# A change to a kernel

A Trainium2 kernel in raw Bass. Each change is traced through the code before it is run; then its result is given, and at the end why.

## The inputs

From the reference program:

~~~python
kernel_name = 'mk_metaformer_d1_conv_nchw256_r2_0886f8'
~~~

The reference program's inputs, by name, type and shape:

~~~text
x: float32 [16, 128, 32, 32]
L0_conv_w_qkv: float32 [768, 128]
L0_conv_w_out: float32 [128, 256]
L0_conv_b_out: float32 [128]
L0_ffn_Wr: float32 [128, 8]
L0_ffn_br: float32 [8]
L0_ffn_W1: float32 [8, 128, 128]
L0_ffn_b1: float32 [8, 128]
L0_ffn_g1: float32 [8, 128]
L0_ffn_be1: float32 [8, 128]
L0_ffn_m1: float32 [8, 128]
L0_ffn_v1: float32 [8, 128]
L0_ffn_W2: float32 [8, 128, 128]
L0_ffn_b2: float32 [8, 128]
L0_ffn_g2: float32 [8, 128]
L0_ffn_be2: float32 [8, 128]
L0_ffn_m2: float32 [8, 128]
L0_ffn_v2: float32 [8, 128]
L0_ffn_Wo: float32 [8, 128, 128]
L0_ffn_bo: float32 [8, 128]
~~~

## The kernel

This version passes the check below. Parts that the changes do not touch are left out, as marked.

~~~python
from contextlib import ExitStack
import numpy as np
import concourse.bass as bass
from concourse import mybir
F32 = mybir.dt.float32
F32R = mybir.dt.float32r
ALU = mybir.AluOpType
ACT = mybir.ActivationFunctionType
AX = mybir.AxisListType
IMAGES, C, SIDE = 16, 128, 32
PIXELS = SIDE * SIDE
CHUNKS = PIXELS // 128
HEADS, HEAD_DIM = 8, 32
LATENT = HEADS * HEAD_DIM
EXPERTS, HIDDEN = 8, 128
BANK = 512
LN_C_EPS, LN_T_EPS, BN_EPS = 1e-6, 1e-5, 1e-3
G1, V1, B1, M1, BE1, G2, V2, B2, M2, BE2 = range(10)
S1, T1, S2 = range(3)
MINUS_HALF, BN_EPS_K, ONE_C = range(3)
CONSTANTS = {MINUS_HALF: -0.5, BN_EPS_K: BN_EPS, ONE_C: 1.0 / C}
TWO_MEAN, DIFFERENCE, SQUARES, BETWEEN, MINUS_MEAN, WITHIN, VARIANCE, RSTD, SHIFT = range(9)
def wait(engine, semaphore, count):
    if not isinstance(count, int) or count > 0:
        engine.wait_ge(semaphore, count)
def at(t, n):
    return isinstance(t, int) and t == n
def metaformer_kernel(nc, x, w_qkv, w_out, b_out, Wr, br, W1, W2, Wo, small, bo, ident_in, heads_in, out):
    SLOTS = IMAGES * EXPERTS
    L3_LAG = 3
    SPREAD = 2
    BRIDGED = 4
    x1_dram = nc.dram_tensor("x1_scratch", [IMAGES, C, PIXELS], F32, kind="Internal").ap()
    xn2_dram = nc.dram_tensor("xn2_scratch", [IMAGES, C, PIXELS], F32, kind="Internal").ap()
    route_dram = nc.dram_tensor("route_scratch", [EXPERTS, PIXELS], F32, kind="Internal").ap()
    with ExitStack() as ctx:
        def sb(name, shape, dt=F32):
            return ctx.enter_context(nc.sbuf_tensor(name, shape, dt))
        def sem(name):
            return ctx.enter_context(nc.semaphore(name))
        psum = ctx.enter_context(nc.psum_tensor("psum", [128, 8, BANK], F32))
        def banks(first, n):
            return psum[:, first:first + n, :].rearrange("p b n -> p (b n)")
        w_hi = sb("w_hi", [128, 3, EXPERTS, 128], F32R)
        w_lo = sb("w_lo", [128, 3, EXPERTS, 128], F32R)
        ident = sb("ident", [128, 128])
        t2 = sb("t2", [HIDDEN, EXPERTS])
        bo_sb = sb("bo_sb", [EXPERTS, C])
        wr_sb = sb("wr_sb", [C, EXPERTS])
        br_sb = sb("br_sb", [128, EXPERTS])
        feat = sb("feat", [128, CHUNKS, C])
        route_all = sb("route_all", [128, EXPERTS, PIXELS])
        def as_tokens(n):
            return route_all[:, n].rearrange("p (n c) -> p n c", n=CHUNKS)
# ... lines 55 to 62 left out
        w_raw = sb("w_raw", [128, 3, EXPERTS, 128])
# ... lines 64 to 71 left out
        const = sb("const", [128, len(CONSTANTS), CHUNKS])
        x_in = [route_all[:, p] for p in (6, 7)]
        x_res = [sb(f"x_res{p}", [C, PIXELS]) for p in range(2)]
        xnT = [as_tokens(n) for n in (4, 5)]
        xn_hi = [sb(f"xn_hi{p}", [C, PIXELS], F32R) for p in range(2)]
        xn_lo = [sb(f"xn_lo{p}", [C, PIXELS], F32R) for p in range(2)]
# ... lines 78 to 92 left out
        p_tok, p_chan, p_k, p_e, p_g = banks(0, 2), banks(2, 2), banks(4, 2), banks(6, 1), banks(7, 1)
# ... lines 94 to 101 left out
        const_set = sem("const_set")
        wT_done, wk_hi_done, wT_moved = sem("wT_done"), sem("wk_hi_done"), sem("wT_moved")
        bn_step, cols_done, bcast_done, scaled = sem("bn_step"), sem("cols_done"), sem("bcast_done"), sem("scaled")
        shift_done, w1_shifted, w_hi_done, w_split = sem("shift_done"), sem("w1_shifted"), sem("w_hi_done"), sem("w_split")
        k_done, ctx_done, tx_done, y_done = sem("k_done"), sem("ctx_done"), sem("tx_done"), sem("y_done")
        m_done, mx_done, e_done, g_done = sem("m_done"), sem("mx_done"), sem("e_done"), sem("g_done")
# ... lines 108 to 122 left out
        def rounds(engine, step):
            def valid(t):
                return dict(s=t + 2 < IMAGES, a=0 <= t + 1 < IMAGES, b=0 <= t < IMAGES, c=0 <= t - 1 < IMAGES,
                            f=0 <= t - 2 < IMAGES, d=0 <= t - 3 < IMAGES)
            for t in range(-2, 5):
                step(t, t % 2, **valid(t))
            with engine.Fori(0, (IMAGES - 8) // 2) as i:
                for t in (5, 6):
                    step(2 * i + t, t % 2, s=True, a=True, b=True, c=True, f=True, d=True)
            for t in range(IMAGES - 3, IMAGES):
                step(t, t % 2, **valid(t))
        def x1_tokens(image):
            return xT if at(image, IMAGES - 1) else x1T
        def norm1_split(image):
            return 5 if at(image, 0) else 0
        def norm2_split(image):
            return 5 if isinstance(image, int) and image >= IMAGES - 3 else 3
        def last_round(step, t):
            step(t, t % 2, s=False, a=False, b=False, c=t == IMAGES, f=t <= IMAGES + 1, d=True)
# ... lines 142 to 149 left out
        routeT = sb("routeT", [EXPERTS, PIXELS])
        bias_out = x1T[:].rearrange("p n c -> p (n c)")
        xs_in = [sb(f"xs_in{p}", [C, PIXELS]) for p in range(2)]
        xs_hi = [sb(f"xs_hi{p}", [C, PIXELS], F32R) for p in range(2)]
        xs_lo = [sb(f"xs_lo{p}", [C, PIXELS], F32R) for p in range(2)]
        h1_hi = [sb(f"h1_hi{p}", [HIDDEN, PIXELS], F32R) for p in range(2)]
        h1_lo = [sb(f"h1_lo{p}", [HIDDEN, PIXELS], F32R) for p in range(2)]
        h2 = [sb(f"h2_{p}", [HIDDEN, PIXELS]) for p in range(2)]
        h2w = [w_raw[:, p].rearrange("p e h -> p (e h)") for p in range(2)]
        h2_hi = [sb(f"h2_hi{p}", [HIDDEN, PIXELS], F32R) for p in range(2)]
        h2_lo = [sb(f"h2_lo{p}", [HIDDEN, PIXELS], F32R) for p in range(2)]
        y_out = sb("y_out", [C, PIXELS])
        feat_most = y_out
        z1, z2, y = [banks(4, 2), banks(6, 2)], banks(0, 2), banks(2, 2)
        xs_loaded = [sem(f"xs_loaded{p}") for p in range(2)]
        route_stored = sem("route_stored")
        route_loaded = [sem(f"route_loaded{e}") for e in range(EXPERTS)]
# ... lines 167 to 170 left out
        spread, spread_moved = sem("spread"), [sem(f"spread_moved{e}") for e in range(2)]
        bias_done, bias_moved, feat_most_moved = sem("bias_done"), sem("bias_moved"), sem("feat_most_moved")
        l1_done, l2_done, l3_done = sem("l1_done"), sem("l2_done"), sem("l3_done")
        h1_hi_done, h1_lo_done, h2_done = sem("h1_hi_done"), sem("h1_lo_done"), sem("h2_done")
        h2w_done, h2_hi_done, h2_lo_done = sem("h2w_done"), sem("h2_hi_done"), sem("h2_lo_done")
        y_out_moved, last_done = sem("y_out_moved"), sem("last_done")
        xs_hi_done, xs_lo_done, x1_biased, out_done = sem("xs_hi_done"), sem("xs_lo_done"), sem("x1_biased"), sem("out_done")
        def slots(engine, slot):
            period = 2 * EXPERTS
            first = L3_LAG + EXPERTS
            for s in range(BRIDGED, first):
                slot(s, s, s // EXPERTS)
            trips = (SLOTS - first) // period
            with engine.Fori(0, trips) as i:
                for k in range(first, first + period):
                    slot(period * i + k, k % period, 2 * i + k // EXPERTS)
            for s in range(first + trips * period, SLOTS + L3_LAG):
                slot(s, s % period, s // EXPERTS)
        def exists(s):
            return not isinstance(s, int) or 0 <= s < SLOTS
# ... lines 191 to 206 left out
            def step(t, p, s, a, b, c, f, d):
                q = 1 - p
                if not isinstance(t, int) or -1 <= t < IMAGES - 3:
                    sp.wait_ge(tx_done, t + 2)
                    sp.dma_start(x_in[q], x[t + 3]).then_inc(in_loaded[q], 16)
                if at(t, IMAGES - 2):
                    for r in range(2):
                        sp.wait_ge(xn2_stored[r], 16)
                        sp.dma_start(xs_in[r][:], xn2_dram[r]).then_inc(xs_loaded[r], 16)
                if b:
                    if not isinstance(t, int) or t >= 2:
                        sp.wait_ge(x1t_done, t - 1)
                        sp.wait_ge(x1_stored[p], 8 * t - 8 * p)
                    sp.dma_start(x_res[p][:], x[t]).then_inc(res_loaded[p], 16)
                if d:
                    sp.wait_ge(xn2_moved, t - 2)
                    sp.dma_start(xn2_dram[t - 3], xn2[q][:]).then_inc(xn2_stored[q], 16)
                if c:
                    sp.wait_ge(x1_done, t)
                    sp.dma_start(x1_dram[t - 1], x_res[q][:]).then_inc(x1_stored[q], 16)
# ... lines 227 to 239 left out
            def load(b, p):
                sp.wait_ge(xs_lo_done, b - 1)
                sp.wait_ge(xs_hi_done, b - 1)
                sp.dma_start(xs_in[p][:], xn2_dram[b]).then_inc(xs_loaded[p], 16)
                sp.wait_ge(out_done, b - 1)
                sp.dma_start(out[b - 2], x_res[p][:]).then_inc(out_stored[p], 16)
                sp.wait_ge(out_stored[p], 8 * b - 8 * p)
                sp.dma_start(x_res[p][:], x1_dram[b]).then_inc(x1_loaded[p], 16)
# ... lines 248 to 260 left out
        def _(pe):
            pe.wait_ge(ident_loaded, 16)
            def step(t, p, s, a, b, c, f, d):
# ... lines 264 to 267 left out
                    shift_weights()
                if c:
                    pe.wait_ge(g_moved, t)
                    for j in range(2):
                        half = slice(128 * j, 128 * (j + 1))
                        mm = pe.matmul(p_g[:, 256 + 128 * j:256 + 128 * (j + 1)], wvT[:, half], gT[:, half], start=True, stop=True)
                    mm.then_inc(ctx_done, 1)
                if f:
                    pe.wait_ge(x1_done, t - 1)
# ... lines 277 to 296 left out
                if c:
                    pe.wait_ge(y_moved, t)
                    for j in range(2):
                        mm = pe.matmul(p_g[:, 256:384], wqkv_sb[:, j, :], y_sb[:, j, :], start=j == 0, stop=j == 1)
                    mm.then_inc(m_done, 1)
                if b:
                    turn_e(t, 0, 0)
                if s:
                    pe.wait_ge(in_loaded[p], 8 * t + (24 if p else 32))
                    if f:
                        pe.wait_ge(copy2_done, t - 1)
# ... lines 308 to 347 left out
            def spread_scales(dst, col):
                for e in range(EXPERTS):
                    mm = pe.transpose(dst[:, 128 * e:128 * (e + 1)], cols[:, col, e:e + 1].to_broadcast([128, 128]), ident[:])
                mm.then_inc(bcast_done, 1)
            def shift_weights():
                pe.wait_ge(scaled, 2)
                for e in range(EXPERTS):
                    pe.matmul(p_late[:, 128 * e:128 * (e + 1)], minus_mean[:], w_raw[:, 0, e, :], start=True, stop=False)
                    mm = pe.matmul(p_late[:, 128 * e:128 * (e + 1)], cols[:, T1, e:e + 1].to_broadcast([128, 128]), ident[:],
                                   start=False, stop=True)
                mm.then_inc(shift_done, 1)
            def turn(dst, chunk):
                return turn_part(dst, 128, chunk)
            def turn_part(dst, rows, chunk):
                for n in range(CHUNKS):
                    mm = pe.transpose(dst[0:rows, 128 * n:128 * (n + 1)], chunk(n), ident[:])
                return mm
            def k_half(t, p, j):
                half = slice(128 * j, 128 * (j + 1))
                if j == 0:
                    pe.wait_ge(xn_lo_done, t + 1)
                wait(pe, exp_done, 2 * t + j)
                for n in range(2):
                    px = slice(BANK * n, BANK * (n + 1))
                    for w, xs in ((wkT_hi, xn_hi), (wkT_lo, xn_hi), (wkT_hi, xn_lo)):
                        mm = pe.matmul(p_k[:, px], w[:, half], xs[p][:, px],
                                       start=w is wkT_hi and xs is xn_hi, stop=xs is xn_lo)
                    mm.then_inc(k_done, 1)
            def turn_e(t, j, h):
                if h == 0:
                    pe.wait_ge(exp_done, 2 * t + j + 1)
                if isinstance(t, int) and t == j == h == 0:
                    pe.wait_ge(w1_shifted, 1)
                wait(pe, e_moved, 4 * t + 2 * j + h)
                for n in range(4):
                    chunk = 4 * h + n
                    mm = pe.transpose(p_e[:, 128 * n:128 * (n + 1)], ek[j][:, 128 * chunk:128 * (chunk + 1)], ident[:])
                mm.then_inc(e_done, 1)
            def add_g(t, p, j, h):
                pe.wait_ge(e_moved, 4 * t + 2 * j + h + 1)
                for n in range(4):
                    chunk = 4 * h + n
                    mm = pe.matmul(p_g[:, 128 * j:128 * (j + 1)], xnT[p][:, chunk, :], ekT[j][:, chunk, :],
                                   start=chunk == 0, stop=chunk == CHUNKS - 1)
                if (j, h) == (1, 1):
                    mm.then_inc(g_done, 1)
            def layer(dst, which, e, hi, lo, first, last):
                for w, part in ((w_hi, hi), (w_lo, hi), (w_hi, lo)):
                    for n in range(2):
                        px = slice(BANK * n, BANK * (n + 1))
                        mm = pe.matmul(dst[:, px], w[:, which, e, :], part[:, px],
                                       start=first and w is w_hi and part is hi, stop=last and part is lo, skip_group_check=True)
                return mm
            def layer1(s, k, image):
                e, p = k % EXPERTS, k // EXPERTS
                if e == 0:
                    pe.wait_ge(xs_lo_done, image + 1)
                wait(pe, h1_lo_done, s - 1)
                layer(z1[k % 2], 0, e, xs_hi[p], xs_lo[p], True, True).then_inc(l1_done, 1)
            def layer2(s, k):
                pe.wait_ge(h1_lo_done, s + 1)
                wait(pe, h2_done, s)
                layer(z2, 1, k % EXPERTS, h1_hi[k % 2], h1_lo[k % 2], True, True).then_inc(l2_done, 1)
            def layer3(s, k, image):
                e, r = (k - L3_LAG) % EXPERTS, (k - L3_LAG) % 2
                pe.wait_ge(h2_lo_done, s - L3_LAG + 1)
                if e == 0:
                    wait(pe, y_out_moved, image)
                if isinstance(s, int) and s == SLOTS - 1 + L3_LAG:
                    for n in range(2):
                        px = slice(BANK * n, BANK * (n + 1))
                        for w, part in ((w_hi, h2_hi), (w_lo, h2_hi), (w_hi, h2_lo)):
                            mm = pe.matmul(y[:, px], w[:, 2, e, :], part[r][:, px], start=False, stop=part is h2_lo,
                                           skip_group_check=True)
                        mm.then_inc(l3_done, 1)
                else:
                    layer(y, 2, e, h2_hi[r], h2_lo[r], e == 0, e == EXPERTS - 1).then_inc(l3_done, 1)
# ... lines 425 to 439 left out
            for n in range(CHUNKS):
                mm = pe.matmul(z1[0][:, EXPERTS * n:EXPERTS * (n + 1)], featT[:, 128 * n:128 * (n + 1)], wr_sb[:], start=True, stop=True)
            mm.then_inc(logits_done, 1)
            layer1(3, 3, 0)
            pe.wait_ge(xn2_moved, IMAGES)
            pe.wait_ge(route_done, 1)
            turn_part(y, EXPERTS, lambda n: route[:, n, :]).then_inc(routeT_done, 1)
            turn(z1[0], lambda n: route[:, n, 0:1].to_broadcast([128, 128])).then_inc(spread, 1)
            pe.wait_ge(routeT_moved, 1)
            turn(y, lambda n: route[:, n, 1:2].to_broadcast([128, 128])).then_inc(spread, 1)
            pe.wait_ge(h2_done, 2)
            for n in range(2):
                mm = pe.matmul(z2[:, BANK * n:BANK * (n + 1)], bo_sb[:], routeT[:, BANK * n:BANK * (n + 1)], start=True, stop=True)
            mm.then_inc(bias_done, 1)
            pe.wait_ge(spread_moved[1], 1)
            layer3(3, 3, 0)
            pe.wait_ge(bias_moved, 1)
            layer2(2, 2)
            pe.wait_ge(spread_moved[0], 1)
            def slot(s, k, image):
                if exists(s):
                    layer1(s, k, image)
                if exists(s - 1):
                    layer2(s - 1, k - 1)
                if exists(s - L3_LAG):
                    layer3(s, k, image)
            slots(pe, slot)
        @block.scalar
        def _(act):
            def expert_weights_high(k):
                nc.scalar.copy(w_hi[:, k].rearrange("p e h -> p (e h)"),
                               w_raw[:, k].rearrange("p e h -> p (e h)")).then_inc(w_hi_done, 1)
            def step(t, p, s, a, b, c, f, d):
                q = 1 - p
                if at(t, -1):
                    act.wait_ge(expert_w, 6 * 16)
                    expert_weights_high(2)
                if at(t, 0):
                    act.wait_ge(scaled, 2)
                    expert_weights_high(1)
                if c:
                    act.wait_ge(g_done, t)
                    wait(act, ctx_done, t - 1)
                    nc.scalar.copy(gT[:], p_g[:, 0:LATENT]).then_inc(g_moved, 1)
                if b:
                    exp_half(t, p, 0)
                if at(t, 0):
                    act.wait_ge(w1_shifted, 1)
                    expert_weights_high(0)
                if f:
                    act.wait_ge(x1t_done, t - 1)
                    if x1_tokens(t - 2) is x1T:
                        wait(act, norm2_first, t - 2)
                        wait(act, norm2_last, t - 2)
                    else:
                        act.wait_ge(norm1_done, IMAGES)
                    nc.scalar.copy(x1_tokens(t - 2)[:], p_tok).then_inc(copy2_done, 1)
                if d:
                    act.wait_ge(xn2t_done, t - 2)
                    if not isinstance(t, int) or t >= 5:
                        act.wait_ge(xn2_stored[q], 8 * t - 24 - 8 * q)
                    nc.scalar.activation(xn2[q][:], p_chan, ACT.Copy, bias=1.0).then_inc(xn2_moved, 1)
                if c:
                    act.wait_ge(m_done, t)
                    wait(act, mx_done, t - 1)
                    nc.scalar.copy(mT_hi[:], p_g[:, 256:384]).then_inc(m_hi_done, 1)
                if b:
                    move_e(t, 0, 0)
                    exp_half(t, p, 1)
                if s:
                    act.wait_ge(tx_done, t + 3)
                    wait(act, norm1_done, t + 2)
                    if at(t, -1):
                        act.wait_ge(norm1_first, 1)
                    nc.scalar.copy(xT[:], p_tok).then_inc(copy1_done, 1)
                if at(t, -2):
                    act.wait_ge(wT_done, 1)
                    nc.scalar.copy(wkT_hi[:], p_chan[:, 0:LATENT]).then_inc(wk_hi_done, 1)
                if at(t, IMAGES - 1):
                    act.wait_ge(xs_loaded[0], 16)
                    nc.scalar.copy(xs_hi[0][:], xs_in[0][:]).then_inc(xs_hi_done, 1)
                if b:
                    move_e(t, 0, 1)
                    move_e(t, 1, 0)
                if a:
                    act.wait_ge(xnt_done, t + 2)
                    wait(act, mx_done, t)
                    nc.scalar.copy(xn_hi[q][:], p_chan).then_inc(xn_hi_done, 1)
                if b:
                    move_e(t, 1, 1)
            def move_e(t, j, h):
                act.wait_ge(e_done, 4 * t + 2 * j + h + 1)
                wait(act, g_done, t)
                nc.scalar.copy(ekT[j][:, 4 * h:4 * h + 4, :].rearrange("p n d -> p (n d)"), p_e).then_inc(e_moved, 1)
            def exp_half(t, p, j):
                act.wait_ge(negmax_done, 2 * t + j + 1)
                wait(act, e_done, 4 * t + 2 * j - 2)
                if j == 0:
                    wait(act, rsum_done, t - 1)
                nc.scalar.activation(ek[j], p_k, ACT.Exp, bias=negmax[:, j:j + 1],
                                     accum_out=sums[p][:, j:j + 1]).then_inc(exp_done, 1)
            def h1_high(s, k):
                r = k % 2
                act.wait_ge(l1_done, s + 1)
                wait(act, l2_done, s - 1)
                nc.scalar.activation(h1_hi[r][:], z1[r], ACT.Relu).then_inc(h1_hi_done, 1)
            def hidden2(s, k):
                r, e = k % 2, k % EXPERTS
                act.wait_ge(l2_done, s + 1)
                wait(act, h2w_done, s - 1)
                nc.scalar.activation(h2[r][:], z2, ACT.Relu, bias=t2[:, e:e + 1]).then_inc(h2_done, 1)
            def h2_high(s, k):
                r = k % 2
                act.wait_ge(h2w_done, s + 1)
                wait(act, l3_done, s - 1)
                nc.scalar.copy(h2_hi[r][:], h2w[r]).then_inc(h2_hi_done, 1)
            rounds(act, step)
            last_round(step, IMAGES)
            h1_high(0, 0)
            last_round(step, IMAGES + 1)
            h1_high(1, 1)
            hidden2(0, 0)
            act.wait_ge(turned, 1)
            nc.scalar.mul(feat_most[:], p_chan, 1.0 / IMAGES).then_inc(feat_most_moved, 1)
            h1_high(2, 2)
            act.wait_ge(feat_moved, 1)
            last_round(step, IMAGES + 2)
            hidden2(1, 1)
            act.wait_ge(step_done, 3)
            nc.scalar.activation(grown[:].rearrange("p n e -> p (n e)"), shifted[:].rearrange("p n e -> p (n e)"), ACT.Exp).then_inc(grown_done, 1)
            act.wait_ge(routeT_done, 1)
            nc.scalar.copy(routeT[:], y[0:EXPERTS, :]).then_inc(routeT_moved, 1)
            h2_high(0, 0)
            act.wait_ge(spread, 2)
            nc.scalar.copy(route_all[:, 1, :], y).then_inc(spread_moved[1], 1)
            act.wait_ge(bias_done, 1)
            nc.scalar.copy(bias_out, z2).then_inc(bias_moved, 1)
            nc.scalar.copy(route_all[:, 0, :], z1[0]).then_inc(spread_moved[0], 1)
            h1_high(3, 3)
            hidden2(2, 2)
            h2_high(1, 1)
            def slot(s, k, image):
                if k % EXPERTS == 3 and exists(s - EXPERTS):
                    act.wait_ge(l3_done, s - 3)
                    wait(act, out_done, image - 1)
                    nc.scalar.copy(y_out[:], y).then_inc(y_out_moved, 1)
                if exists(s):
                    h1_high(s, k)
                if exists(s - 1):
                    hidden2(s - 1, k - 1)
                if exists(s - 2):
                    h2_high(s - 2, k - 2)
                if k % EXPERTS == 4 and exists(s + EXPERTS):
                    p = 1 - k // EXPERTS
                    act.wait_ge(xs_loaded[p], 8 * image + (16 if p else 24))
                    wait(act, l1_done, s - 4)
                    nc.scalar.copy(xs_hi[p][:], xs_in[p][:]).then_inc(xs_hi_done, 1)
            slots(act, slot)
        @block.vector
        def _(dve):
            flat = [w_raw[:, k].rearrange("p e h -> p (e h)") for k in range(3)]
            def low_part(k, count):
                dve.wait_ge(w_hi_done, count)
                nc.vector.tensor_tensor(w_lo[:, k].rearrange("p e h -> p (e h)"), flat[k],
                                        w_hi[:, k].rearrange("p e h -> p (e h)").bitcast(F32), ALU.subtract).then_inc(w_split, 1)
            def step(t, p, s, a, b, c, f, d):
# ... lines 606 to 647 left out
                    ins.then_inc(y_moved, 1)
                if b:
                    head_max(t, 1)
                if f and not b:
                    halves(1, x1_tokens(t - 2), t - 2)
                if c:
                    dve.wait_ge(m_hi_done, t)
                    nc.vector.tensor_tensor(mT_lo[:], p_g[:, 256:384], mT_hi[:].bitcast(F32), ALU.subtract).then_inc(m_lo_done, 1)
                if f and b:
                    halves(1, x1_tokens(t - 2), t - 2)
# ... lines 658 to 674 left out
                    statistics(0, t + 2, LN_C_EPS)
                if at(t, 0):
                    low_part(0, 3)
                if at(t, -2):
                    dve.wait_ge(wk_hi_done, 1)
                    nc.vector.tensor_tensor(wkT_lo[:], p_chan[:, 0:LATENT], wkT_hi[:].bitcast(F32), ALU.subtract)
                    nc.vector.tensor_copy(wvT[:], p_chan[:, LATENT:2 * LATENT])
                    nc.vector.tensor_copy(woutT[:].rearrange("p j c -> p (j c)"), p_chan[:, BANK:BANK + LATENT]).then_inc(wT_moved, 1)
            def halves(k, tokens, image):
                dve.wait_ge((copy1_done, copy2_done)[k], image + 1)
                for n in range(CHUNKS):
                    ins = nc.vector.bn_stats(st[k][:, n, :], tokens[:, n, :])
                ins.then_inc(stats_done[k], 1)
            def statistics(k, image, eps):
                h, o = st[k], ln[k]
                dve.wait_ge(stats_done[k], image + 1)
                wait(dve, ln_done[k], image)
                nc.vector.tensor_tensor(o[:, TWO_MEAN], h[:, :, 1], h[:, :, 4], ALU.add)
                nc.vector.tensor_tensor(o[:, DIFFERENCE], h[:, :, 1], h[:, :, 4], ALU.subtract)
                nc.vector.tensor_tensor(o[:, SQUARES], h[:, :, 2], h[:, :, 5], ALU.add).then_inc(sums_done[k], 1)
                dve.wait_ge(sums_done[k], image + 1)
                nc.vector.scalar_tensor_tensor(out=o[:, BETWEEN], in0=o[:, DIFFERENCE], scalar=0.25, in1=o[:, DIFFERENCE],
                                               op0=ALU.mult, op1=ALU.mult)
                nc.vector.tensor_scalar(o[:, MINUS_MEAN], o[:, TWO_MEAN], -0.5, None, ALU.mult)
                nc.vector.tensor_scalar(o[:, WITHIN], o[:, SQUARES], 1.0 / C, eps, ALU.mult, ALU.add).then_inc(terms_done[k], 1)
                dve.wait_ge(terms_done[k], image + 1)
                nc.vector.tensor_tensor(o[:, VARIANCE], o[:, WITHIN], o[:, BETWEEN], ALU.add).then_inc(var_done[k], 1)
            def head_max(t, j):
                for n in range(2):
                    dve.wait_ge(k_done, 4 * t + 2 * j + n + 1)
                    nc.vector.tensor_reduce(rawmax[:, j, n:n + 1], p_k[:, BANK * n:BANK * (n + 1)], AX.X, ALU.max).then_inc(max_done, 1)
                dve.wait_ge(max_done, 4 * t + 2 * j + 2)
                wait(dve, exp_done, 2 * t + j - 1)
                nc.vector.tensor_scalar(negmax[:, j:j + 1], rawmax[:, j, 0:1], rawmax[:, j, 1:2], -1.0,
                                        ALU.max, ALU.mult).then_inc(negmax_done, 1)
            def h1_low(s, k):
                r = k % 2
                dve.wait_ge(h1_hi_done, s + 1)
                nc.vector.scalar_tensor_tensor(out=h1_lo[r][:], in0=z1[r], scalar=0.0, in1=h1_hi[r][:].bitcast(F32),
                                               op0=ALU.max, op1=ALU.subtract).then_inc(h1_lo_done, 1)
            def weigh(s, k):
                r, e = k % 2, k % EXPERTS
                dve.wait_ge(h2_done, s + 1)
                if isinstance(s, int) and s < EXPERTS:
                    dve.wait_ge(*((spread_moved[1], 1) if s == 1 else (route_loaded[s], 16)))
                wait(dve, h2_hi_done, s - 1)
                wait(dve, h2_lo_done, s - 1)
                nc.vector.tensor_tensor(h2w[r], h2[r][:], route_all[:, e, :], ALU.mult).then_inc(h2w_done, 1)
            def h2_low(s, k):
                r = k % 2
                dve.wait_ge(h2_hi_done, s + 1)
                nc.vector.tensor_tensor(h2_lo[r][:], h2w[r], h2_hi[r][:].bitcast(F32), ALU.subtract).then_inc(h2_lo_done, 1)
            rounds(dve, step)
            last_round(step, IMAGES)
            last_round(step, IMAGES + 1)
# ... lines 730 to 744 left out
            dve.wait_ge(grown_done, 1)
            nc.vector.tensor_reduce(total[:], grown[:], AX.X, ALU.add).then_inc(step_done, 1)
            dve.wait_ge(step_done, 4)
            nc.vector.reciprocal(share[:], total[:]).then_inc(step_done, 1)
            dve.wait_ge(step_done, 5)
            nc.vector.tensor_tensor(route[:], grown[:], share[:].unsqueeze(2).to_broadcast([128, CHUNKS, EXPERTS]),
                                    ALU.mult).then_inc(route_done, 1)
            dve.wait_ge(h2_done, 1)
            dve.wait_ge(spread, 1)
            nc.vector.tensor_tensor(h2w[0], h2[0][:], z1[0], ALU.mult).then_inc(h2w_done, 1)
            h2_low(0, 0)
            weigh(1, 1)
            h1_low(3, 3)
            weigh(2, 2)
            h2_low(1, 1)
            def slot(s, k, image):
                if exists(s):
                    h1_low(s, k)
                if exists(s - 1):
                    weigh(s - 1, k - 1)
                if exists(s - 2):
                    h2_low(s - 2, k - 2)
            slots(dve, slot)
            dve.wait_ge(x1_biased, IMAGES)
            for n in range(2):
                dve.wait_ge(l3_done, SLOTS + n)
                px = slice(BANK * n, BANK * (n + 1))
                nc.vector.tensor_tensor(x_res[1][:, px], y[:, px], x_res[1][:, px], ALU.add).then_inc(last_done, 1)
        @block.gpsimd
        def _(pool):
            nc.gpsimd.memset(minus_mean[:], -1.0 / 128).then_inc(const_set, 1)
            nc.gpsimd.memset(feat[:], 0.0).then_inc(const_set, 1)
            for k, value in CONSTANTS.items():
                nc.gpsimd.memset(const[:, k], value).then_inc(const_set, 1)
            pool.wait_ge(const_set, 2 + len(CONSTANTS))
            steps = [0]
            def bn(ins):
                steps[0] += 1
                ins.then_inc(bn_step, 1)
                pool.wait_ge(bn_step, steps[0])
            pool.wait_ge(small_loaded, 16)
            for k, (g, v, b, m, be, s) in enumerate(((G1, V1, B1, M1, BE1, S1), (G2, V2, B2, M2, BE2, S2))):
                bn(nc.gpsimd.tensor_tensor(bn_std[:, k], small_sb[:, v], const[:, BN_EPS_K], ALU.add))
# ... lines 788 to 793 left out
                    bn(nc.gpsimd.tensor_tensor(cols[:, T1], bn_std[:, k], const[:, ONE_C], ALU.mult))
                else:
                    nc.gpsimd.tensor_tensor(t2[:], bn_tmp[:, k], small_sb[:, be], ALU.add).then_inc(cols_done, 1)
            def statistics(k, image):
                o = ln[k]
                pool.wait_ge(var_done[k], image + 1)
                nc.gpsimd.tensor_tensor(o[:, RSTD], o[:, VARIANCE], const[:, MINUS_HALF], ALU.pow).then_inc(rstd_done[k], 1)
                pool.wait_ge(rstd_done[k], image + 1)
                nc.gpsimd.tensor_tensor(o[:, SHIFT], o[:, MINUS_MEAN], o[:, RSTD], ALU.mult).then_inc(ln_done[k], 1)
            def norm(k, dst, src, chunks, done):
                nc.gpsimd.tensor_tensor(ln_wait[:], const[:, ONE_C], const[:, ONE_C], ALU.add)
                for n in chunks:
                    ins = nc.gpsimd.tensor_scalar(dst[:, n, :], src[:, n, :], ln[k][:, RSTD, n:n + 1], ln[k][:, SHIFT, n:n + 1],
                                                  ALU.mult, ALU.add)
                ins.then_inc(done, 1)
            def split_low(b, p):
                pool.wait_ge(xs_hi_done, b + 1)
                nc.gpsimd.tensor_tensor(xs_lo[p][:], xs_in[p][:], xs_hi[p][:].bitcast(F32), ALU.subtract).then_inc(xs_lo_done, 1)
            def step(t, p, s, a, b, c, f, d):
                q = 1 - p
                if a:
                    pool.wait_ge(ln_done[0], t + 2)
                    wait(pool, g_done, t)
                    norm(0, xnT[q], xT, range(norm1_split(t + 1), CHUNKS), norm1_done)
                if d and (not isinstance(t, int) or t < IMAGES + 2):
                    pool.wait_ge(norm2_first, t - 2)
                    pool.wait_ge(norm2_last, t - 2)
                    wait(pool, feat_done, t - 3)
                    nc.gpsimd.tensor_tensor(feat[:], feat[:], xn2T[:], ALU.add).then_inc(feat_done, 1)
                if at(t, IMAGES - 1):
                    split_low(0, 0)
                if f:
                    statistics(1, t - 2)
                    pool.wait_ge(ln_done[1], t - 1)
                    wait(pool, xn2t_done, t - 2)
                    wait(pool, feat_done, t - 2)
                    norm(1, xn2T, x1_tokens(t - 2), range(norm2_split(t - 2), CHUNKS), norm2_last)
                if s:
                    wait(pool, norm1_done, t + 2)
                    statistics(0, t + 2)
            rounds(pool, step)
            def bias_x1(b, p):
                pool.wait_ge(x1_loaded[p], 8 * b + (8 if p else 16))
                nc.gpsimd.tensor_tensor(x_res[p][:], x_res[p][:], bias_out, ALU.add).then_inc(x1_biased, 1)
            def finish(b, p):
                pool.wait_ge(y_out_moved, b + 1)
                pool.wait_ge(x1_biased, b + 1)
                nc.gpsimd.tensor_tensor(x_res[p][:], y_out[:], x_res[p][:], ALU.add).then_inc(out_done, 1)
            for t in range(IMAGES, IMAGES + 3):
                last_round(step, t)
            pool.wait_ge(bias_moved, 1)
            bias_x1(0, 0)
            with pool.Fori(0, IMAGES // 2 - 1) as i:
                for p in (1, 0):
                    split_low(2 * i + (1 if p else 2), p)
                    finish(2 * i + (0 if p else 1), 1 - p)
                    bias_x1(2 * i + (1 if p else 2), p)
            split_low(IMAGES - 1, 1)
            finish(IMAGES - 2, 0)
            bias_x1(IMAGES - 1, 1)
def kernel(x, L0_conv_w_qkv, L0_conv_w_out, L0_conv_b_out, L0_ffn_Wr, L0_ffn_br, L0_ffn_W1, L0_ffn_b1, L0_ffn_g1,
           L0_ffn_be1, L0_ffn_m1, L0_ffn_v1, L0_ffn_W2, L0_ffn_b2, L0_ffn_g2, L0_ffn_be2, L0_ffn_m2, L0_ffn_v2,
           L0_ffn_Wo, L0_ffn_bo):
    import concourse.bacc as bacc
    from concourse.bass_utils import run_bass_kernel_spmd as run
    small = np.stack([np.asarray(a) for a in (
        L0_ffn_g1, L0_ffn_v1, L0_ffn_b1, L0_ffn_m1, L0_ffn_be1,
        L0_ffn_g2, L0_ffn_v2, L0_ffn_b2, L0_ffn_m2, L0_ffn_be2)]).transpose(2, 0, 1)
    arrays = {
        "x": np.asarray(x).reshape(IMAGES, C, PIXELS),
        "w_qkv": np.asarray(L0_conv_w_qkv),
        "w_out": np.asarray(L0_conv_w_out),
        "b_out": np.asarray(L0_conv_b_out).reshape(C, 1),
        "Wr": np.asarray(L0_ffn_Wr),
        "br": np.ascontiguousarray(np.broadcast_to(np.asarray(L0_ffn_br)[None, :], (128, EXPERTS))),
        "W1": np.asarray(L0_ffn_W1),
        "W2": np.asarray(L0_ffn_W2),
        "Wo": np.asarray(L0_ffn_Wo),
        "small": np.ascontiguousarray(small),
        "bo": np.asarray(L0_ffn_bo),
        "ident": np.eye(128, dtype=np.float32),
        "heads": np.kron(np.eye(128 // HEAD_DIM), np.ones((HEAD_DIM, HEAD_DIM))).astype(np.float32),
    }
    nc = bacc.Bacc("TRN2", target_bir_lowering=False, num_devices=1)
    arrays = {f"in_{name}": np.ascontiguousarray(a) for name, a in arrays.items()}
    args = [nc.dram_tensor(name, a.shape, F32, kind="ExternalInput").ap() for name, a in arrays.items()]
    out = nc.dram_tensor("out_0", [IMAGES, C, PIXELS], F32, kind="ExternalOutput").ap()
    metaformer_kernel(nc, *args, out)
    result = run(nc, [arrays], core_ids=[0]).results[0]["out_0"]
    return result.reshape(IMAGES, C, SIDE, SIDE)
~~~

## The check

Each version is built for the chip and then run in the instruction-level simulator with its race detector on. The run must end, and the outputs must be finite and agree with the reference within bounds. A version can fail by a data race, a semaphore race, a deadlock, NaN or inf, wrong values, a read of memory that it has not written, or a refusal by the build. The simulator fills memory that was never written with NaN and refuses most reads of bytes that still belong to an earlier tile. The race detector takes semaphore waits and drains, with what follows from them, as order. Queue order serves between TensorE's matmuls and transposes, except in the row-tile case below; on another engine it does not order a compute instruction's write after an earlier compute instruction's read, whatever the distance. It also counts as data races, when nothing orders them, two engines on one PSUM bank and 32-partition quadrant, reads included; two matmuls from different row tiles of one tiling mode into one bank and quadrant; and two Pool instructions in which different Q7 cores both read or both write the same 16 partitions, the cores being counted from each operand's start partition. A wait on an engine's compute instruction covers its earlier compute instructions. Most reads of SBUF or PSUM bytes last written under another tensor's name are refused, padding included.

## Change 1, to the kernel above

~~~diff
--- before.py
+++ after.py
@@ -17,8 +17,8 @@
 LN_C_EPS, LN_T_EPS, BN_EPS = 1e-6, 1e-5, 1e-3
 G1, V1, B1, M1, BE1, G2, V2, B2, M2, BE2 = range(10)
 S1, T1, S2 = range(3)
-MINUS_HALF, BN_EPS_K, ONE_C = range(3)
-CONSTANTS = {MINUS_HALF: -0.5, BN_EPS_K: BN_EPS, ONE_C: 1.0 / C}
+MINUS_HALF, BN_EPS_K, ONE_C, MINUS_ONE = range(4)
+CONSTANTS = {MINUS_HALF: -0.5, BN_EPS_K: BN_EPS, ONE_C: 1.0 / C, MINUS_ONE: -1.0}
 TWO_MEAN, DIFFERENCE, SQUARES, BETWEEN, MINUS_MEAN, WITHIN, VARIANCE, RSTD, SHIFT = range(9)
 def wait(engine, semaphore, count):
     if not isinstance(count, int) or count > 0:
@@ -27,7 +27,8 @@
     return isinstance(t, int) and t == n
 def metaformer_kernel(nc, x, w_qkv, w_out, b_out, Wr, br, W1, W2, Wo, small, bo, ident_in, heads_in, out):
     SLOTS = IMAGES * EXPERTS
-    L3_LAG = 3
+    L3_LAG = 4
+    RING = 4
     SPREAD = 2
     BRIDGED = 4
     x1_dram = nc.dram_tensor("x1_scratch", [IMAGES, C, PIXELS], F32, kind="Internal").ap()
@@ -45,7 +46,10 @@
         w_lo = sb("w_lo", [128, 3, EXPERTS, 128], F32R)
         ident = sb("ident", [128, 128])
         t2 = sb("t2", [HIDDEN, EXPERTS])
+        minus_t2 = sb("minus_t2", [HIDDEN, EXPERTS])
+        t2_diag = sb("t2_diag", [HIDDEN, EXPERTS, EXPERTS + 1])
         bo_sb = sb("bo_sb", [EXPERTS, C])
+        bo_full = sb("bo_full", [EXPERTS, C])
         wr_sb = sb("wr_sb", [C, EXPERTS])
         br_sb = sb("br_sb", [128, EXPERTS])
         feat = sb("feat", [128, CHUNKS, C])
@@ -154,12 +158,11 @@
         xs_lo = [sb(f"xs_lo{p}", [C, PIXELS], F32R) for p in range(2)]
         h1_hi = [sb(f"h1_hi{p}", [HIDDEN, PIXELS], F32R) for p in range(2)]
         h1_lo = [sb(f"h1_lo{p}", [HIDDEN, PIXELS], F32R) for p in range(2)]
-        h2 = [sb(f"h2_{p}", [HIDDEN, PIXELS]) for p in range(2)]
-        h2w = [w_raw[:, p].rearrange("p e h -> p (e h)") for p in range(2)]
-        h2_hi = [sb(f"h2_hi{p}", [HIDDEN, PIXELS], F32R) for p in range(2)]
-        h2_lo = [sb(f"h2_lo{p}", [HIDDEN, PIXELS], F32R) for p in range(2)]
-        y_out = sb("y_out", [C, PIXELS])
-        feat_most = y_out
+        z2_early = [sb(f"z2_early{p}", [HIDDEN, PIXELS]) for p in range(2)]
+        feat_most = sb("feat_most", [C, PIXELS])
+        h2w = [w_raw[:, p].rearrange("p e h -> p (e h)") for p in range(3)] + [feat_most[:]]
+        h2_hi = [sb(f"h2_hi{p}", [HIDDEN, PIXELS], F32R) for p in range(2)] + xn_hi
+        h2_lo = [sb(f"h2_lo{p}", [HIDDEN, PIXELS], F32R) for p in range(2)] + xn_lo
         z1, z2, y = [banks(4, 2), banks(6, 2)], banks(0, 2), banks(2, 2)
         xs_loaded = [sem(f"xs_loaded{p}") for p in range(2)]
         route_stored = sem("route_stored")
@@ -171,9 +174,10 @@
         spread, spread_moved = sem("spread"), [sem(f"spread_moved{e}") for e in range(2)]
         bias_done, bias_moved, feat_most_moved = sem("bias_done"), sem("bias_moved"), sem("feat_most_moved")
         l1_done, l2_done, l3_done = sem("l1_done"), sem("l2_done"), sem("l3_done")
-        h1_hi_done, h1_lo_done, h2_done = sem("h1_hi_done"), sem("h1_lo_done"), sem("h2_done")
+        h1_hi_done, h1_lo_done, z2_moved = sem("h1_hi_done"), sem("h1_lo_done"), sem("z2_moved")
+        t2_ready, wo_t2_done, bo_full_done = sem("t2_ready"), sem("wo_t2_done"), sem("bo_full_done")
         h2w_done, h2_hi_done, h2_lo_done = sem("h2w_done"), sem("h2_hi_done"), sem("h2_lo_done")
-        y_out_moved, last_done = sem("y_out_moved"), sem("last_done")
+        last_done = sem("last_done")
         xs_hi_done, xs_lo_done, x1_biased, out_done = sem("xs_hi_done"), sem("xs_lo_done"), sem("x1_biased"), sem("out_done")
         def slots(engine, slot):
             period = 2 * EXPERTS
@@ -268,6 +272,8 @@
                     shift_weights()
                 if c:
                     pe.wait_ge(g_moved, t)
+                    if at(t, 1):
+                        pe.wait_ge(bo_full_done, 1)
                     for j in range(2):
                         half = slice(128 * j, 128 * (j + 1))
                         mm = pe.matmul(p_g[:, 256 + 128 * j:256 + 128 * (j + 1)], wvT[:, half], gT[:, half], start=True, stop=True)
@@ -301,6 +307,8 @@
                     mm.then_inc(m_done, 1)
                 if b:
                     turn_e(t, 0, 0)
+                if at(t, 0):
+                    shifts_through_wo()
                 if s:
                     pe.wait_ge(in_loaded[p], 8 * t + (24 if p else 32))
                     if f:
@@ -356,6 +364,12 @@
                     mm = pe.matmul(p_late[:, 128 * e:128 * (e + 1)], cols[:, T1, e:e + 1].to_broadcast([128, 128]), ident[:],
                                    start=False, stop=True)
                 mm.then_inc(shift_done, 1)
+            def shifts_through_wo():
+                pe.wait_ge(t2_ready, 1)
+                for e in range(EXPERTS):
+                    mm = pe.matmul(p_g[0:EXPERTS, 256:384], t2_diag[:].rearrange("p e f -> p (e f)")[:, 8 * e:8 * (e + 1)],
+                                   w_raw[:, 2, e, :], start=e == 0, stop=e == EXPERTS - 1)
+                mm.then_inc(wo_t2_done, 1)
             def turn(dst, chunk):
                 return turn_part(dst, 128, chunk)
             def turn_part(dst, rows, chunk):
@@ -406,13 +420,18 @@
                 layer(z1[k % 2], 0, e, xs_hi[p], xs_lo[p], True, True).then_inc(l1_done, 1)
             def layer2(s, k):
                 pe.wait_ge(h1_lo_done, s + 1)
-                wait(pe, h2_done, s)
+                if isinstance(s, int) and s <= 2:
+                    wait(pe, z2_moved, s)
+                else:
+                    pe.wait_ge(h2w_done, s)
                 layer(z2, 1, k % EXPERTS, h1_hi[k % 2], h1_lo[k % 2], True, True).then_inc(l2_done, 1)
             def layer3(s, k, image):
-                e, r = (k - L3_LAG) % EXPERTS, (k - L3_LAG) % 2
+                e, r = (k - L3_LAG) % EXPERTS, (k - L3_LAG) % RING
                 pe.wait_ge(h2_lo_done, s - L3_LAG + 1)
-                if e == 0:
-                    wait(pe, y_out_moved, image)
+                if isinstance(s, int) and s == L3_LAG:
+                    pe.wait_ge(bias_moved, 1)
+                elif e == 0:
+                    pe.wait_ge(out_done, image)
                 if isinstance(s, int) and s == SLOTS - 1 + L3_LAG:
                     for n in range(2):
                         px = slice(BANK * n, BANK * (n + 1))
@@ -445,16 +464,13 @@
             pe.wait_ge(route_done, 1)
             turn_part(y, EXPERTS, lambda n: route[:, n, :]).then_inc(routeT_done, 1)
             turn(z1[0], lambda n: route[:, n, 0:1].to_broadcast([128, 128])).then_inc(spread, 1)
+            layer2(2, 2)
             pe.wait_ge(routeT_moved, 1)
             turn(y, lambda n: route[:, n, 1:2].to_broadcast([128, 128])).then_inc(spread, 1)
-            pe.wait_ge(h2_done, 2)
+            pe.wait_ge(spread_moved[1], 1)
             for n in range(2):
-                mm = pe.matmul(z2[:, BANK * n:BANK * (n + 1)], bo_sb[:], routeT[:, BANK * n:BANK * (n + 1)], start=True, stop=True)
+                mm = pe.matmul(y[:, BANK * n:BANK * (n + 1)], bo_full[:], routeT[:, BANK * n:BANK * (n + 1)], start=True, stop=True)
             mm.then_inc(bias_done, 1)
-            pe.wait_ge(spread_moved[1], 1)
-            layer3(3, 3, 0)
-            pe.wait_ge(bias_moved, 1)
-            layer2(2, 2)
             pe.wait_ge(spread_moved[0], 1)
             def slot(s, k, image):
                 if exists(s):
@@ -543,50 +559,42 @@
                 act.wait_ge(l1_done, s + 1)
                 wait(act, l2_done, s - 1)
                 nc.scalar.activation(h1_hi[r][:], z1[r], ACT.Relu).then_inc(h1_hi_done, 1)
-            def hidden2(s, k):
-                r, e = k % 2, k % EXPERTS
+            def z2_out(s):
                 act.wait_ge(l2_done, s + 1)
-                wait(act, h2w_done, s - 1)
-                nc.scalar.activation(h2[r][:], z2, ACT.Relu, bias=t2[:, e:e + 1]).then_inc(h2_done, 1)
+                nc.scalar.copy(z2_early[s][:], z2).then_inc(z2_moved, 1)
             def h2_high(s, k):
-                r = k % 2
+                r = k % RING
                 act.wait_ge(h2w_done, s + 1)
-                wait(act, l3_done, s - 1)
+                wait(act, l3_done, s - RING + 1)
                 nc.scalar.copy(h2_hi[r][:], h2w[r]).then_inc(h2_hi_done, 1)
             rounds(act, step)
             last_round(step, IMAGES)
             h1_high(0, 0)
             last_round(step, IMAGES + 1)
             h1_high(1, 1)
-            hidden2(0, 0)
+            z2_out(0)
             act.wait_ge(turned, 1)
             nc.scalar.mul(feat_most[:], p_chan, 1.0 / IMAGES).then_inc(feat_most_moved, 1)
             h1_high(2, 2)
             act.wait_ge(feat_moved, 1)
             last_round(step, IMAGES + 2)
-            hidden2(1, 1)
+            z2_out(1)
             act.wait_ge(step_done, 3)
             nc.scalar.activation(grown[:].rearrange("p n e -> p (n e)"), shifted[:].rearrange("p n e -> p (n e)"), ACT.Exp).then_inc(grown_done, 1)
+            h1_high(3, 3)
             act.wait_ge(routeT_done, 1)
             nc.scalar.copy(routeT[:], y[0:EXPERTS, :]).then_inc(routeT_moved, 1)
-            h2_high(0, 0)
+            act.wait_ge(spread, 1)
+            nc.scalar.copy(route_all[:, 0, :], z1[0]).then_inc(spread_moved[0], 1)
             act.wait_ge(spread, 2)
             nc.scalar.copy(route_all[:, 1, :], y).then_inc(spread_moved[1], 1)
+            h2_high(0, 0)
             act.wait_ge(bias_done, 1)
-            nc.scalar.copy(bias_out, z2).then_inc(bias_moved, 1)
-            nc.scalar.copy(route_all[:, 0, :], z1[0]).then_inc(spread_moved[0], 1)
-            h1_high(3, 3)
-            hidden2(2, 2)
+            nc.scalar.copy(bias_out, y).then_inc(bias_moved, 1)
             h2_high(1, 1)
             def slot(s, k, image):
-                if k % EXPERTS == 3 and exists(s - EXPERTS):
-                    act.wait_ge(l3_done, s - 3)
-                    wait(act, out_done, image - 1)
-                    nc.scalar.copy(y_out[:], y).then_inc(y_out_moved, 1)
                 if exists(s):
                     h1_high(s, k)
-                if exists(s - 1):
-                    hidden2(s - 1, k - 1)
                 if exists(s - 2):
                     h2_high(s - 2, k - 2)
                 if k % EXPERTS == 4 and exists(s + EXPERTS):
@@ -675,6 +683,8 @@
                     statistics(0, t + 2, LN_C_EPS)
                 if at(t, 0):
                     low_part(0, 3)
+                    dve.wait_ge(wo_t2_done, 1)
+                    nc.vector.tensor_tensor(bo_full[:], p_g[0:EXPERTS, 256:384], bo_sb[:], ALU.add).then_inc(bo_full_done, 1)
                 if at(t, -2):
                     dve.wait_ge(wk_hi_done, 1)
                     nc.vector.tensor_tensor(wkT_lo[:], p_chan[:, 0:LATENT], wkT_hi[:].bitcast(F32), ALU.subtract)
@@ -713,17 +723,23 @@
                 nc.vector.scalar_tensor_tensor(out=h1_lo[r][:], in0=z1[r], scalar=0.0, in1=h1_hi[r][:].bitcast(F32),
                                                op0=ALU.max, op1=ALU.subtract).then_inc(h1_lo_done, 1)
             def weigh(s, k):
-                r, e = k % 2, k % EXPERTS
-                dve.wait_ge(h2_done, s + 1)
+                e = k % EXPERTS
+                z = z2
+                if isinstance(s, int) and s < 2:
+                    dve.wait_ge(z2_moved, s + 1)
+                    z = z2_early[s][:]
+                else:
+                    dve.wait_ge(l2_done, s + 1)
                 if isinstance(s, int) and s < EXPERTS:
-                    dve.wait_ge(*((spread_moved[1], 1) if s == 1 else (route_loaded[s], 16)))
-                wait(dve, h2_hi_done, s - 1)
-                wait(dve, h2_lo_done, s - 1)
-                nc.vector.tensor_tensor(h2w[r], h2[r][:], route_all[:, e, :], ALU.mult).then_inc(h2w_done, 1)
-            def h2_low(s, k):
-                r = k % 2
-                dve.wait_ge(h2_hi_done, s + 1)
-                nc.vector.tensor_tensor(h2_lo[r][:], h2w[r], h2_hi[r][:].bitcast(F32), ALU.subtract).then_inc(h2_lo_done, 1)
+                    dve.wait_ge(*((spread_moved[s], 1) if s < SPREAD else (route_loaded[s], 16)))
+                wait(dve, h2_hi_done, s - RING + 1)
+                wait(dve, h2_lo_done, s - RING + 1)
+                nc.vector.scalar_tensor_tensor(out=h2w[k % RING], in0=z, scalar=minus_t2[:, e:e + 1], in1=route_all[:, e, :],
+                                               op0=ALU.max, op1=ALU.mult).then_inc(h2w_done, 1)
+            def finish(b, p):
+                dve.wait_ge(l3_done, EXPERTS * (b + 1))
+                dve.wait_ge(x1_biased, b + 1)
+                nc.vector.tensor_tensor(x_res[p][:], y, x_res[p][:], ALU.add).then_inc(out_done, 1)
             rounds(dve, step)
             last_round(step, IMAGES)
             last_round(step, IMAGES + 1)
@@ -749,21 +765,17 @@
             dve.wait_ge(step_done, 5)
             nc.vector.tensor_tensor(route[:], grown[:], share[:].unsqueeze(2).to_broadcast([128, CHUNKS, EXPERTS]),
                                     ALU.mult).then_inc(route_done, 1)
-            dve.wait_ge(h2_done, 1)
-            dve.wait_ge(spread, 1)
-            nc.vector.tensor_tensor(h2w[0], h2[0][:], z1[0], ALU.mult).then_inc(h2w_done, 1)
-            h2_low(0, 0)
+            h1_low(3, 3)
+            weigh(0, 0)
             weigh(1, 1)
-            h1_low(3, 3)
             weigh(2, 2)
-            h2_low(1, 1)
             def slot(s, k, image):
+                if k % EXPERTS == L3_LAG and exists(s - EXPERTS):
+                    finish(image - 1, 1 - k // EXPERTS)
                 if exists(s):
                     h1_low(s, k)
                 if exists(s - 1):
                     weigh(s - 1, k - 1)
-                if exists(s - 2):
-                    h2_low(s - 2, k - 2)
             slots(dve, slot)
             dve.wait_ge(x1_biased, IMAGES)
             for n in range(2):
@@ -774,9 +786,10 @@
         def _(pool):
             nc.gpsimd.memset(minus_mean[:], -1.0 / 128).then_inc(const_set, 1)
             nc.gpsimd.memset(feat[:], 0.0).then_inc(const_set, 1)
+            nc.gpsimd.memset(t2_diag[:], 0.0).then_inc(const_set, 1)
             for k, value in CONSTANTS.items():
                 nc.gpsimd.memset(const[:, k], value).then_inc(const_set, 1)
-            pool.wait_ge(const_set, 2 + len(CONSTANTS))
+            pool.wait_ge(const_set, 3 + len(CONSTANTS))
             steps = [0]
             def bn(ins):
                 steps[0] += 1
@@ -794,6 +807,9 @@
                     bn(nc.gpsimd.tensor_tensor(cols[:, T1], bn_std[:, k], const[:, ONE_C], ALU.mult))
                 else:
                     nc.gpsimd.tensor_tensor(t2[:], bn_tmp[:, k], small_sb[:, be], ALU.add).then_inc(cols_done, 1)
+            pool.wait_ge(cols_done, 1)
+            nc.gpsimd.tensor_tensor(minus_t2[:], t2[:], const[:, MINUS_ONE], ALU.mult)
+            nc.gpsimd.tensor_copy(t2_diag[:, :, 0], t2[:]).then_inc(t2_ready, 1)
             def statistics(k, image):
                 o = ln[k]
                 pool.wait_ge(var_done[k], image + 1)
@@ -809,6 +825,10 @@
             def split_low(b, p):
                 pool.wait_ge(xs_hi_done, b + 1)
                 nc.gpsimd.tensor_tensor(xs_lo[p][:], xs_in[p][:], xs_hi[p][:].bitcast(F32), ALU.subtract).then_inc(xs_lo_done, 1)
+            def h2_low(s, k):
+                r = k % RING
+                pool.wait_ge(h2_hi_done, s + 1)
+                nc.gpsimd.tensor_tensor(h2_lo[r][:], h2w[r], h2_hi[r][:].bitcast(F32), ALU.subtract).then_inc(h2_lo_done, 1)
             def step(t, p, s, a, b, c, f, d):
                 q = 1 - p
                 if a:
@@ -835,22 +855,20 @@
             def bias_x1(b, p):
                 pool.wait_ge(x1_loaded[p], 8 * b + (8 if p else 16))
                 nc.gpsimd.tensor_tensor(x_res[p][:], x_res[p][:], bias_out, ALU.add).then_inc(x1_biased, 1)
-            def finish(b, p):
-                pool.wait_ge(y_out_moved, b + 1)
-                pool.wait_ge(x1_biased, b + 1)
-                nc.gpsimd.tensor_tensor(x_res[p][:], y_out[:], x_res[p][:], ALU.add).then_inc(out_done, 1)
             for t in range(IMAGES, IMAGES + 3):
                 last_round(step, t)
+            h2_low(0, 0)
+            h2_low(1, 1)
             pool.wait_ge(bias_moved, 1)
             bias_x1(0, 0)
-            with pool.Fori(0, IMAGES // 2 - 1) as i:
-                for p in (1, 0):
-                    split_low(2 * i + (1 if p else 2), p)
-                    finish(2 * i + (0 if p else 1), 1 - p)
-                    bias_x1(2 * i + (1 if p else 2), p)
-            split_low(IMAGES - 1, 1)
-            finish(IMAGES - 2, 0)
-            bias_x1(IMAGES - 1, 1)
+            def slot(s, k, image):
+                if exists(s - 2):
+                    h2_low(s - 2, k - 2)
+                if k % EXPERTS == 5 and exists(s + EXPERTS):
+                    split_low(image + 1, 1 - k // EXPERTS)
+                if k % EXPERTS == 1 and exists(s):
+                    bias_x1(image, k // EXPERTS)
+            slots(pool, slot)
 def kernel(x, L0_conv_w_qkv, L0_conv_w_out, L0_conv_b_out, L0_ffn_Wr, L0_ffn_br, L0_ffn_W1, L0_ffn_b1, L0_ffn_g1,
            L0_ffn_be1, L0_ffn_m1, L0_ffn_v1, L0_ffn_W2, L0_ffn_b2, L0_ffn_g2, L0_ffn_be2, L0_ffn_m2, L0_ffn_v2,
            L0_ffn_Wo, L0_ffn_bo):
~~~

### Trace

1. Hunks in order.
- `MINUS_ONE` becomes a fourth row of `const`.
- `L3_LAG = 4`, `RING = 4`; `first` becomes 12.
- New SBUF tensors `minus_t2`, `t2_diag` [128, 8, 9], `bo_full`.
- `h2`, `y_out` go; `z2_early`, `feat_most` come. Rings of four: `h2w` is `w_raw[:, 0..2]` plus `feat_most`, `h2_hi` gains `xn_hi`, `h2_lo` gains `xn_lo`.
- Semaphores `z2_moved`, `t2_ready`, `wo_t2_done`, `bo_full_done` come; `h2_done`, `y_out_moved` go.
- PE step: `bo_full_done` wait at t = 1; `shifts_through_wo()` at t = 0 into `p_g[0:8, 256:384]`, bank 7.
- `layer2`, `layer3`: new waits, `r` modulo `RING`.
- PE bridge: `layer2(2, 2)` earlier, bias matmul into `y` (banks 2, 3), `layer3(3, 3, 0)` removed.
- ACT: `z2_out` replaces `hidden2`, bridge reordered, `y_out` copy removed.
- DVE: `bo_full` add at t = 0, `weigh` reads `z2`, `finish` moves in, `h2_low` moves out.
- Pool: `t2_diag` memset, `minus_t2`, `h2_low`, new slot loop.

2. Is the algebra kept? `relu(z + t2) = max(z, -t2) + t2`. `weigh` forms `max(z, -t2) * route`; the rest is `route_e * (Wo_e^T t2_e)`, folded into `bo_full`. `t2_diag[:, e, 0]` sits at flat column 9e. The window `8e:8e+8` holds 9e at offset e, and no other multiple of 9: e = 1 covers 8..15 (9), e = 7 covers 56..63 (63). Matmul e adds `t2_e^T Wo_e` to row e. The indices are right.

3. Is bank 7 ordered at t = 0 on PE and DVE? The DVE add waits `wo_t2_done` 1, and the context matmul at t = 1 waits `bo_full_done` 1. The same bank also takes `add_g(0, p, j, h)`, which writes `p_g[:, 0:256]` on all partitions, quadrant 0 included. Its printed wait is `e_moved >= 4t + 2j + h + 1`, an ACT count that follows only `e_done` and earlier ACT waits. ACT's waits before `move_e(0, 0, 0)` are `scaled`, `negmax_done` 1, `w1_shifted`, `e_done` 1. `negmax_done` 1 comes from `head_max(0, 0)`, which stands before `head_max(t, 1)` and thus before the add at the end of DVE's step 0. None of these follows `bo_full_done`. The calls of `add_g` are left out (partly left out: step), so whether they fall between the shift matmuls and the t = 1 wait is not settled here.

4. The same bank from ACT: at t = 1, `nc.scalar.copy(gT[:], p_g[:, 0:LATENT])` reads bank 7 on all quadrants after `act.wait_ge(g_done, 1)`; `ctx_done` at 0 is skipped. Beyond those listed in step 3, ACT's step-0 wait on DVE is `negmax_done` 2, from `head_max(0, 1)`, printed before the add. The others are PE counts: `tx_done` 3, `xnt_done` 2, `e_done` up to 4, and `norm1_done` 2 from Pool. The only PE wait on `bo_full_done` stands after `pe.wait_ge(g_moved, 1)`, so it follows this copy and cannot precede it. `g_done` 1 must be raised before `g_moved` 1, hence before that wait. Therefore the last `add_g` of image 0 and the ACT copy both lie before the only wait on `bo_full_done`. For `add_g` issued before `shifts_through_wo()` its `e_moved` 4 would need `e_done` 4, yet `turn_e(0, 0, 0)` (count 1) is the line just before the shift call. So `add_g(0, p, 1, 1)` comes after the shift matmuls and before the wait. The Trainium skill, "PSUM — Partial Sum Buffer", states that two engines on one bank and quadrant collide even at disjoint columns. The DVE read of `p_g[0:8, 256:384]` is unordered, by any printed line, against PE's `add_g` writes and ACT's read.

5. Could an indirect chain close it? To put the add first, it would need a PE or ACT wait, direct or through another engine, on the add or on a DVE instruction later than the add. After the add DVE goes to step 1. PE's step-0 waits on DVE concern `xn_lo_done`, `scaled` and `w1_shifted`, all issued in DVE steps -1 or 0 ahead of the add, which is the last active instruction of step 0 (`at(t, -2)` is false). A wait on DVE step 1 work from within PE's image-0 `add_g` is not printed. The suspicion stays open as a bank conflict.

6. Do accumulation bits break? The shift group opens with `start=True` at e = 0 and its eight matmuls run back to back. `add_g` chunk 0 for image 0 needs `e_moved` 1 and follows; its start clears bits, not data, so columns 256:384 survive until read. Values are safe.

7. Inputs of the new setup. `shifts_through_wo` reads `w_raw[:, 2]` with only `t2_ready`; but `turn_e(0, 0, 0)` waits `exp_done` 1, which follows ACT's `expert_w` wait at t = -1, so the load is covered. The load of `bo_sb` is left out, and the DVE add now reads it far earlier than PE did; whether the load is ordered before it is not settled here, a second candidate race. `minus_t2` is covered: `t2_ready` rides on the later Pool copy, PE waits on it, DVE waits `wo_t2_done`. `t2` follows `cols_done` 1; the memset follows `const_set` 7 = 3 + 4.

8. Bridge. PE `turn(z1[0], …)` then `layer2(2, 2)` waits `h1_lo_done` 3 and `z2_moved` 2, both earlier in their queues. ACT `h1_high(3, 3)` waits `l1_done` 4, `l2_done` 2. The bias matmul into `y` waits `spread_moved[1]`, and `layer3(4, 4, 0)` waits `bias_moved`. Slot 4 `layer1` follows `spread_moved[0]`. `weigh(2, 2)` reads `z2` after `l2_done` 3; `layer2(3, 3)` waits `h2w_done` 3. `weigh(3)` writes `feat_most`, whose reader is left out. No cycle appears.

9. Rings. `h2_high(s)` waits `l3_done >= s - 3`, the layer-3 of item s - 4, same slot. `weigh(s)` waits both halves of item s - 4. Pool `h2_low(s)` overwrites `h2_lo[r]` after `h2_hi_done` s + 1, which inherits that `l3_done`. The period 16 is a multiple of 4; k - 1 = -1 gives slot 3, matching item 15.

10. Slots. Prologue 4..11, trips = 116 // 16 = 7, tail 124..131. At s = 12 DVE `finish(0, 1 - 0)`? k = 12 gives `1 - 12 // 8 = 0`, so `finish(0, 0)`, waiting `l3_done` 8 (slot 11) and `x1_biased` 1; PE's `layer3(12)` waits `out_done` 1. Inside the loop k runs 12..27 but is passed `k % period`; k = 20 becomes 4 and gives `finish(1, 1)`. Pool: `split_low(1, 1)` at s = 5, `bias_x1(1, 1)` at s = 9, `bias_x1(15, 1)` at s = 121. `bias_x1(2, 0)` at 17 needs `load(2)`, needing `out_done` 1 from slot 12. The last `finish` is image 14 at s = 124; `l3_done` ends at 129. Counts agree; SBUF shrinks by 4 KiB against under 1 KiB added.

11. Weighing. The expert phase closes on printed waits. The first fault met is in round t = 0 to 1: the DVE read of bank 7, quadrant 0, has no order against `add_g` of image 0 or the `gT` copy, since the sole `bo_full_done` wait comes after both. The early `bo_sb` read, if unordered, ranks second and is of the same kind. The expected failure is a data race.

Verdict before the run: it fails with a data race (chance of passing: 12 in 100).

### Result

The version failed with a data race.

~~~text
PsumBankConflict: PSUM bank conflict (core 0): DVE READ(psum) and the earlier PE WRITE(psum) both use PSUM bank 7, partitions 0-31, and nothing orders them: the earlier instruction is PE instruction #130 and engine DVE is only synchronized with PE instructions through #114.
Prior Instruction I-445 :  PE Matmult out=[dt.float32@psum_set+3712:[[4096, 128], [1, 128]]] in=[dt.float32@route_all_set+3968:[[8192, 128], [1, 128]], dt.float32@route_all_set+4992:[[8192, 128], [1, 128]]] start_tensor_calc=False stop_tensor_calc=True tile_size=(128, 128) tile_position=(0, 0)  update:S[g_done]++1
Current Instruction I-3192 : DVE TensorTensor wait:S[wo_t2_done]>=1 out=[dt.float32@bo_full_set:[[128, 8], [1, 128]]] in=[dt.float32@psum_set+3840:[[4096, 8], [1, 128]], dt.float32@bo_sb_set:[[128, 8], [1, 128]]] op=AluOpType.add  update:S[bo_full_done]++1
~~~

## Trying a fix

Steps 3 and 4 found this. The earlier instruction, PE #130 with `g_done`, is `add_g(0, p, 1, 1)`; the current one is the `bo_full` add. DVE is synchronized through PE #114 only, the last shift matmul, which raises `wo_t2_done`.

~~~diff
--- before.py
+++ after.py
@@ -273,6 +273,4 @@
                 if c:
                     pe.wait_ge(g_moved, t)
-                    if at(t, 1):
-                        pe.wait_ge(bo_full_done, 1)
                     for j in range(2):
                         half = slice(128 * j, 128 * (j + 1))
@@ -308,6 +306,4 @@
                 if b:
                     turn_e(t, 0, 0)
-                if at(t, 0):
-                    shifts_through_wo()
                 if s:
                     pe.wait_ge(in_loaded[p], 8 * t + (24 if p else 32))
@@ -368,5 +364,5 @@
                 pe.wait_ge(t2_ready, 1)
                 for e in range(EXPERTS):
-                    mm = pe.matmul(p_g[0:EXPERTS, 256:384], t2_diag[:].rearrange("p e f -> p (e f)")[:, 8 * e:8 * (e + 1)],
+                    mm = pe.matmul(y[0:EXPERTS, 0:128], t2_diag[:].rearrange("p e f -> p (e f)")[:, 8 * e:8 * (e + 1)],
                                    w_raw[:, 2, e, :], start=e == 0, stop=e == EXPERTS - 1)
                 mm.then_inc(wo_t2_done, 1)
@@ -462,4 +458,6 @@
             layer1(3, 3, 0)
             pe.wait_ge(xn2_moved, IMAGES)
+            shifts_through_wo()
+            pe.wait_ge(bo_full_done, 1)
             pe.wait_ge(route_done, 1)
             turn_part(y, EXPERTS, lambda n: route[:, n, :]).then_inc(routeT_done, 1)
@@ -684,6 +682,4 @@
                 if at(t, 0):
                     low_part(0, 3)
-                    dve.wait_ge(wo_t2_done, 1)
-                    nc.vector.tensor_tensor(bo_full[:], p_g[0:EXPERTS, 256:384], bo_sb[:], ALU.add).then_inc(bo_full_done, 1)
                 if at(t, -2):
                     dve.wait_ge(wk_hi_done, 1)
@@ -763,4 +759,6 @@
             dve.wait_ge(step_done, 4)
             nc.vector.reciprocal(share[:], total[:]).then_inc(step_done, 1)
+            dve.wait_ge(wo_t2_done, 1)
+            nc.vector.tensor_tensor(bo_full[:], y[0:EXPERTS, 0:128], bo_sb[:], ALU.add).then_inc(bo_full_done, 1)
             dve.wait_ge(step_done, 5)
             nc.vector.tensor_tensor(route[:], grown[:], share[:].unsqueeze(2).to_broadcast([128, CHUNKS, EXPERTS]),
~~~

After `xn2_moved` 16, `y` is likely idle; PE's next write there waits for `bo_full_done`. DVE waits for `wo_t2_done` before `weigh(2, 2)` overwrites `w_raw[:, 2]`. `grown_done` already follows `z2_out(1)`, so PE's `layer1(3, 3, 0)` has its `h1_lo_done` 2 and no cycle appears. The `bo_sb` load likely precedes the later add. The main risk is a second fault in the reordered bridge or the rings that the first one hid. Chance of passing: 77 in 100.

The patched version passed the check.

The run confirms that in the bridge the `bo_full` add is ordered (not run on a chip). The patch cures the fault, though `pe.wait_ge(bo_full_done, 1)` is more than needed: the add precedes `route` in DVE's queue, so `route_done` covers it. Given up is the early product in round 0; PE waited for DVE before `turn_part` already, by `route_done`. That `y` is idle and `bo_sb` loaded there was guessed from left-out lines.

One sentence before the patch is wrong: PE #114 is not the last shift matmul. `statistics(0, t + 2, LN_C_EPS)` stands before the add and waits, through `stats_done[0]` and `copy1_done`, for `tx_done` 3, which belongs to the image whose `in_loaded` wait PE meets after the shift call. DVE was thus synchronized past the shift matmuls, but still not as far as PE #130.

## Why change 1 failed

The Trainium skill, "PSUM — Partial Sum Buffer", gives the rule that the check applies: two engines on one bank and quadrant must be ordered, whatever the columns. It states that an overlap raises `PSUM_COLLISION` and mostly gives readers wrong data, so on a chip `bo_full` could come out wrong whenever the two overlap (not run). Before the change the bias matmul took `bo_sb` directly, and the printed DVE read of `p_g` stood under `c`, from t = 1, behind `m_hi_done`.

The trace in hindsight. Steps 3 and 4 decided it; step 4 placed the last `add_g` of image 0 before the only `bo_full_done` wait. Step 5's doubt about an indirect chain is settled: the message shows no such order.

Step 10 is false in "SBUF shrinks by 4 KiB": the two `h2` tensors and `y_out` (12 KiB per partition) give way to the two `z2_early` tensors and `feat_most` (12 KiB), so SBUF grows by the small tensors, under 1 KiB. Its slot counts hold.

Steps 3 and 5 rested on the left-out PE step, step 8 on the left-out reader of `feat_most`. Step 7's second fault, the early `bo_sb` read, stays a guess: no run reported it, and the patched version reads `bo_sb` later, in the bridge.

To carry over. When a change borrows spare columns of a PSUM bank for a one-off result, list every access to that bank and quadrant that may run near the producing matmul or its evacuation. Check that each of them is ordered, before or after, against the producing matmul and against the evacuation wherever the engines differ, and not only against the next writer of the same columns.
